# Splitting the held embedding tables: raw copies staged through PSUM for the low-part subtraction

A Trainium2 kernel in raw Bass, reviewed for correctness before it was run.

## The reference

~~~python
import numpy as np
import jax
import jax.numpy as jnp
def _softmax(x, axis=-1):
    return jax.nn.softmax(x, axis=axis)
def _gelu(x):
    return jax.nn.gelu(x, approximate=True)
def _silu(x):
    return jax.nn.silu(x)
def _sigmoid(x):
    return jax.nn.sigmoid(x)
def _layernorm(x, axis=-1, eps=1e-05):
    m = jnp.mean(x, axis=axis, keepdims=True)
    v = jnp.var(x, axis=axis, keepdims=True)
    return (x - m) / jnp.sqrt(v + eps)
def _scatter_add(tgt, idx, src, axis=0):
    return tgt.at[idx].add(src)
def _segment_sum(src, seg, n):
    return jax.ops.segment_sum(src, seg, n)
kernel_name = 'mk_dlrm_tower_d1_rec_r8_1a6e3d'
def setup_inputs(seed: int=0):
    np.random.seed(seed)
    _w = jnp.asarray
    def _rec_inputs():
        import jax
        import jax.numpy as jnp
        _tk = jax.random.key(seed)
        ids = jnp.stack([jax.random.randint(jax.random.fold_in(_tk, 200 + f), (2048,), 0, v, jnp.int32) for f, v in enumerate([1250, 1250, 1000, 1000, 1000, 1000, 1250, 125000, 12500, 1000, 1250, 12500, 1000, 1250, 12500, 1250, 12500, 1000, 12500, 12500, 12500, 1000, 1250, 1250, 1000, 1000])], axis=1)
        tbl_0 = 0.05 * jax.random.normal(jax.random.fold_in(_tk, 500 + 0), (1250, 128), jnp.float32)
        tbl_1 = 0.05 * jax.random.normal(jax.random.fold_in(_tk, 500 + 1), (1250, 128), jnp.float32)
        tbl_2 = 0.05 * jax.random.normal(jax.random.fold_in(_tk, 500 + 2), (1000, 128), jnp.float32)
        tbl_3 = 0.05 * jax.random.normal(jax.random.fold_in(_tk, 500 + 3), (1000, 128), jnp.float32)
        tbl_4 = 0.05 * jax.random.normal(jax.random.fold_in(_tk, 500 + 4), (1000, 128), jnp.float32)
        tbl_5 = 0.05 * jax.random.normal(jax.random.fold_in(_tk, 500 + 5), (1000, 128), jnp.float32)
        tbl_6 = 0.05 * jax.random.normal(jax.random.fold_in(_tk, 500 + 6), (1250, 128), jnp.float32)
        tbl_7 = 0.05 * jax.random.normal(jax.random.fold_in(_tk, 500 + 7), (125000, 128), jnp.float32)
        tbl_8 = 0.05 * jax.random.normal(jax.random.fold_in(_tk, 500 + 8), (12500, 128), jnp.float32)
        tbl_9 = 0.05 * jax.random.normal(jax.random.fold_in(_tk, 500 + 9), (1000, 128), jnp.float32)
        tbl_10 = 0.05 * jax.random.normal(jax.random.fold_in(_tk, 500 + 10), (1250, 128), jnp.float32)
        tbl_11 = 0.05 * jax.random.normal(jax.random.fold_in(_tk, 500 + 11), (12500, 128), jnp.float32)
        tbl_12 = 0.05 * jax.random.normal(jax.random.fold_in(_tk, 500 + 12), (1000, 128), jnp.float32)
        tbl_13 = 0.05 * jax.random.normal(jax.random.fold_in(_tk, 500 + 13), (1250, 128), jnp.float32)
        tbl_14 = 0.05 * jax.random.normal(jax.random.fold_in(_tk, 500 + 14), (12500, 128), jnp.float32)
        tbl_15 = 0.05 * jax.random.normal(jax.random.fold_in(_tk, 500 + 15), (1250, 128), jnp.float32)
        tbl_16 = 0.05 * jax.random.normal(jax.random.fold_in(_tk, 500 + 16), (12500, 128), jnp.float32)
        tbl_17 = 0.05 * jax.random.normal(jax.random.fold_in(_tk, 500 + 17), (1000, 128), jnp.float32)
        tbl_18 = 0.05 * jax.random.normal(jax.random.fold_in(_tk, 500 + 18), (12500, 128), jnp.float32)
        tbl_19 = 0.05 * jax.random.normal(jax.random.fold_in(_tk, 500 + 19), (12500, 128), jnp.float32)
        tbl_20 = 0.05 * jax.random.normal(jax.random.fold_in(_tk, 500 + 20), (12500, 128), jnp.float32)
        tbl_21 = 0.05 * jax.random.normal(jax.random.fold_in(_tk, 500 + 21), (1000, 128), jnp.float32)
        tbl_22 = 0.05 * jax.random.normal(jax.random.fold_in(_tk, 500 + 22), (1250, 128), jnp.float32)
        tbl_23 = 0.05 * jax.random.normal(jax.random.fold_in(_tk, 500 + 23), (1250, 128), jnp.float32)
        tbl_24 = 0.05 * jax.random.normal(jax.random.fold_in(_tk, 500 + 24), (1000, 128), jnp.float32)
        tbl_25 = 0.05 * jax.random.normal(jax.random.fold_in(_tk, 500 + 25), (1000, 128), jnp.float32)
        _rk = jax.random.fold_in(_tk, 7)
        r_dense_x = -0.000514642 + 1.00011 * jax.random.normal(jax.random.fold_in(_rk, 101), (2048, 128), jnp.float32)
        W_top1 = 0.0456912 * jax.random.normal(jax.random.fold_in(_tk, 801), (479, 512), jnp.float32)
        W_top2 = 0.0441942 * jax.random.normal(jax.random.fold_in(_tk, 802), (512, 256), jnp.float32)
        W_top3 = 0.0625 * jax.random.normal(jax.random.fold_in(_tk, 803), (256, 1), jnp.float32)
        b_top1 = jnp.zeros((512,), jnp.float32)
        b_top2 = jnp.zeros((256,), jnp.float32)
        return (r_dense_x, ids, tbl_0, tbl_1, tbl_2, tbl_3, tbl_4, tbl_5, tbl_6, tbl_7, tbl_8, tbl_9, tbl_10, tbl_11, tbl_12, tbl_13, tbl_14, tbl_15, tbl_16, tbl_17, tbl_18, tbl_19, tbl_20, tbl_21, tbl_22, tbl_23, tbl_24, tbl_25, W_top1, b_top1, W_top2, b_top2, W_top3)
    r_dense_x, ids, tbl_0, tbl_1, tbl_2, tbl_3, tbl_4, tbl_5, tbl_6, tbl_7, tbl_8, tbl_9, tbl_10, tbl_11, tbl_12, tbl_13, tbl_14, tbl_15, tbl_16, tbl_17, tbl_18, tbl_19, tbl_20, tbl_21, tbl_22, tbl_23, tbl_24, tbl_25, W_top1, b_top1, W_top2, b_top2, W_top3 = _rec_inputs()
    def _L0_rec_setup():
        import jax, jax.numpy as jnp
        import numpy as np
        F = 26
        D = 128
        B = 2048
        _TRIU_I, _TRIU_J = np.triu_indices(F + 1, k=1)
        _TRIU_I = jnp.asarray(_TRIU_I)
        _TRIU_J = jnp.asarray(_TRIU_J)
        key = jax.random.key(seed)
        k1, k2 = jax.random.split(key)
        sparse_x = jax.random.normal(k1, (B, F, D), dtype=jnp.float32)
        dense_x = jax.random.normal(k2, (B, D), dtype=jnp.float32)
        return {'sparse_x': sparse_x, 'dense_x': dense_x}
    _L0_rec_all = _L0_rec_setup()
    _L0_rec_in = {k: v for k, v in _L0_rec_all.items() if k in ()}
    del _L0_rec_all
    return {'r_dense_x': r_dense_x, 'ids': ids, 'tbl_0': tbl_0, 'tbl_1': tbl_1, 'tbl_2': tbl_2, 'tbl_3': tbl_3, 'tbl_4': tbl_4, 'tbl_5': tbl_5, 'tbl_6': tbl_6, 'tbl_7': tbl_7, 'tbl_8': tbl_8, 'tbl_9': tbl_9, 'tbl_10': tbl_10, 'tbl_11': tbl_11, 'tbl_12': tbl_12, 'tbl_13': tbl_13, 'tbl_14': tbl_14, 'tbl_15': tbl_15, 'tbl_16': tbl_16, 'tbl_17': tbl_17, 'tbl_18': tbl_18, 'tbl_19': tbl_19, 'tbl_20': tbl_20, 'tbl_21': tbl_21, 'tbl_22': tbl_22, 'tbl_23': tbl_23, 'tbl_24': tbl_24, 'tbl_25': tbl_25, 'W_top1': W_top1, 'b_top1': b_top1, 'W_top2': W_top2, 'b_top2': b_top2, 'W_top3': W_top3}
def reference(r_dense_x, ids, tbl_0, tbl_1, tbl_2, tbl_3, tbl_4, tbl_5, tbl_6, tbl_7, tbl_8, tbl_9, tbl_10, tbl_11, tbl_12, tbl_13, tbl_14, tbl_15, tbl_16, tbl_17, tbl_18, tbl_19, tbl_20, tbl_21, tbl_22, tbl_23, tbl_24, tbl_25, W_top1, b_top1, W_top2, b_top2, W_top3):
    import jax
    import jax.numpy as jnp
    def _L0_rec_ref(sparse_x, dense_x):
        import jax, jax.numpy as jnp
        import numpy as np
        F = 26
        D = 128
        B = 2048
        _TRIU_I, _TRIU_J = np.triu_indices(F + 1, k=1)
        _TRIU_I = jnp.asarray(_TRIU_I)
        _TRIU_J = jnp.asarray(_TRIU_J)
        combined = jnp.concatenate([sparse_x, dense_x[:, None, :]], axis=1)
        interact = jnp.einsum('bfd,bgd->bfg', combined, combined)
        return interact[:, _TRIU_I, _TRIU_J]
    e = jnp.stack([tbl_0[ids[:, 0]], tbl_1[ids[:, 1]], tbl_2[ids[:, 2]], tbl_3[ids[:, 3]], tbl_4[ids[:, 4]], tbl_5[ids[:, 5]], tbl_6[ids[:, 6]], tbl_7[ids[:, 7]], tbl_8[ids[:, 8]], tbl_9[ids[:, 9]], tbl_10[ids[:, 10]], tbl_11[ids[:, 11]], tbl_12[ids[:, 12]], tbl_13[ids[:, 13]], tbl_14[ids[:, 14]], tbl_15[ids[:, 15]], tbl_16[ids[:, 16]], tbl_17[ids[:, 17]], tbl_18[ids[:, 18]], tbl_19[ids[:, 19]], tbl_20[ids[:, 20]], tbl_21[ids[:, 21]], tbl_22[ids[:, 22]], tbl_23[ids[:, 23]], tbl_24[ids[:, 24]], tbl_25[ids[:, 25]]], axis=1)
    z = _L0_rec_ref(e, r_dense_x)
    z = z.reshape(z.shape[0], -1)
    h = jnp.concatenate([z, r_dense_x], axis=1)
    h = jnp.maximum(h @ W_top1 + b_top1, 0.0)
    h = jnp.maximum(h @ W_top2 + b_top2, 0.0)
    y = h @ W_top3
    return y
_drawn_inputs = setup_inputs
def setup_inputs(seed=0):
    import zlib
    import numpy as np
    out = dict(_drawn_inputs(seed))
    spreads = {'b_top1': (0.0, 0.1), 'b_top2': (0.0, 0.1)}
    factors = {}
    for name, (base, spread) in spreads.items():
        noise = np.random.default_rng([zlib.crc32(name.encode()), seed]).standard_normal(out[name].shape)
        drawn = base * np.exp(spread * noise) if base else spread * noise
        out[name] = jnp.asarray(drawn.astype(out[name].dtype))
    for name, factor in factors.items():
        out[name] = (out[name] * factor).astype(out[name].dtype)
    return out
~~~

## The kernel before

This version passed the check below.

~~~python
import concourse.bass as bass
from concourse import mybir
from contextlib import ExitStack
import math
def diagonals(features):
    wide = features - 1
    half = wide // 2
    short = (half - 1) // 3
    split = 2 * short + 1
    first = [1, short + 1, split + 1]
    rest = [(half + 1, 0, half), (split, 0, half), (split, half, half)]
    return [[(n * wide, first[c] + n, 0, wide) for n in range(short)] + [(short * wide, *rest[c])] for c in range(3)]
def pairs(features):
    out = []
    for chunk in diagonals(features):
        for _, d, first, rows in chunk:
            for i in range(first, first + rows):
                a, b = i, i + d
                if b >= features:
                    a, b = i + 1, b - features
                out.append((min(a, b), max(a, b)))
    return out
def dlrm_tower_kernel(nc, x_t, ids_g, ids_h, gathered, held, w1, b1, w2, b2, w3, out):
    fp32 = mybir.dt.float32
    f32r = mybir.dt.float32r
    i32 = mybir.dt.int32
    u32 = mybir.dt.uint32
    ALU = mybir.AluOpType
    ACT = mybir.ActivationFunctionType
    UC = x_t.shape[1]
    UNITS, NH = ids_h.shape[0], ids_h.shape[1] // UC
    D = gathered[0].shape[1]
    B = UNITS * UC
    NG = len(gathered)
    F = NG + 1 + NH
    DENSE = NG
    TILE = 128
    UNIT = UC // TILE
    S = 4
    SIDES = 2
    PAIR = S // SIDES
    M = PAIR * F
    SIDE = 128 // SIDES
    FR = F + 1
    ROWS_UP = SIDE * (SIDES - 1) + M + 1
    BANK = 512
    GB = 8
    BATCHES = UC // S // GB
    HALF = BATCHES // UNIT
    GROUPS = UC // S
    PAIRS = F * (F - 1) // 2
    ZC = 3
    ZR = PAIRS // ZC
    CHUNKS = diagonals(F)
    H1, H2 = w1.shape[1], w2.shape[1]
    N1, N2 = H1 // 128, H2 // 128
    HR = held.shape[0]
    HC = held.shape[1] // (NH * D)
    PIECES = 2
    PC = HC // PIECES
    SLOTS = NH
    PER_ROW = 2
    AHEAD = 2
    BANKS = [(f, min(4, NG - f)) for f in range(0, NG, 4)]
    NB = len(BANKS)
    NP = -(-NH // 2)
    RING = 3
    GRING = 2
    assert UNIT == 2 and N1 == 4 and N2 == 2 and NH % 2 == 0
    assert ZC * ZR == PAIRS and HR == 128 and PC * PIECES == HC and NH % PER_ROW == 0 and GB * M <= BANK
    def merged(*spans):
        at = [(start + (end - start) * (n + 0.5) / len(steps), m, n, step)
              for m, (steps, start, end) in enumerate(spans) for n, step in enumerate(steps)]
        return [step for *_, step in sorted(at)]
    HELD_BACK = [("l1", n) for n in range(N1)] + [("l2", n) for n in range(N2)]
    def steps(later, last=False):
        rows = [("rows", w) for w in range(UNIT * NB)]
        tables = [("held", o) for o in range(NH)]
        gram = [("gram", b) for b in range(BATCHES)]
        z = [("z", c) for c in range(ZC)] if later else []
        l1 = [("l1", n) for n in range(N1)] if later and not last else []
        l2 = [("l2", n) for n in range(N2)] + [("weigh", 0)] if later and not last else []
        l3 = [("l3", 0)] if later and not last else []
        following = [("next hot", (o, q)) for o in range(2) for q in range(PIECES)]
        found = []
        for step in merged((rows[:NB], 0.05, 0.8), (tables, 0, 1), ([("dense", 0)], 0.6, 0.8), (z, 0.58, 0.64),
                           (l1, 0.74, 1)):
            found.append(step)
            if step[0] == "held" and step[1] + 2 < NH:
                found += [("hot", (step[1] + 2, q)) for q in range(PIECES)]
        found += merged((rows[NB:], 0, 1), (gram[:HALF], 0.1, 1), (l2, 0, 0.7), (following[:PIECES], 0, 1))
        return found + [("parts", 0)] + merged((gram[HALF:], 0, 1), (l3, 0, 0.1), (following[PIECES:], 0, 1))
    def is_last(j):
        return j == UNITS - 1
    order = steps(False)
    ring = [(kind, k if kind == "rows" else k // 2) for kind, k in order
            if kind == "rows" or (kind == "held" and k % 2 == 0)]
    NE = len(ring)
    place = {bank: e for e, bank in enumerate(ring)}
    copies = [("dense", 0) if kind == "dense" else (kind, k) if kind == "rows" else (kind, k // 2) for kind, k in order
              if kind in ("rows", "dense") or (kind == "held" and k % 2 == 1)]
    def by_vector(kind, k):
        return False
    act_nth = {c: n for n, c in enumerate(c for c in copies if not by_vector(*c))}
    dve_nth = {c: n for n, c in enumerate(c for c in copies if by_vector(*c))}
    NA, NV = len(act_nth), len(dve_nth)
    def products_by_vector(b):
        return False
    GV = sum(products_by_vector(b) for b in range(BATCHES))
    GA = BATCHES - GV
    ctx = ExitStack()
    with ctx:
        placed_at = {}
        def sb(name, shape, dt):
            placed_at[name] = -(-nc.sbuf_base // 32) * 32
            return ctx.enter_context(nc.sbuf_tensor(name, shape, dt))
        def sem(name):
            return ctx.enter_context(nc.semaphore(name))
        gram = sb("gram", [ROWS_UP, PAIR, F, GROUPS], fp32)
        z_h = sb("z_h", [ZR, ZC, UC], f32r)
        z_l = sb("z_l", [ZR, ZC, UC], f32r)
        h1_h = sb("h1_h", [128, N1, UC], f32r)
        h1_x = sb("h1_x", [128, 2, UC], fp32)
        h2 = nc.alloc_sbuf_tensor_at("h2", [128, N2, UC], fp32, offset=placed_at["z_h"])
        y = nc.alloc_sbuf_tensor_at("y", [1, UC], fp32, offset=placed_at["h1_x"])
        def raw_and_low(name, shape, raw_shape=None, raw_name=None):
            low = sb(name, shape, f32r)
            return nc.alloc_sbuf_tensor_at(raw_name or name[:-1] + "raw", raw_shape or shape, fp32,
                                           offset=placed_at[name]), low
        idx = sb("idx", [128, B // TILE, NG], i32)
        emb = sb("emb", [128, UNIT, NG, D], fp32)
        z_raw, h1_l = raw_and_low("h1_l", [128, N1, UC], [ZR, ZC, UC], "z_raw")
        dense = sb("dense", [128, UC], fp32)
        ident = sb("ident", [128, 128], fp32)
        row_ids = sb("row_ids", [HR, HC], i32)
        ids_row = sb("ids_row", [128, SLOTS, UC], i32)
        hot = sb("hot", [HR, 2, HC, UC], f32r)
        late = {}
        late_at = placed_at["hot"]
        for name, shape, dt in (("z_raw", [ZR, ZC, UC], fp32), ("z_h", [ZR, ZC, UC], f32r), ("z_l", [ZR, ZC, UC], f32r),
                                ("den_h", [128, S, GROUPS], f32r), ("den_l", [128, S, GROUPS], f32r),
                                ("weigh", [128, 2, UC], fp32), ("y", [1, UC], fp32)):
            late[name] = nc.alloc_sbuf_tensor_at("late_" + name, shape, dt, offset=late_at)
            late_at += 4 * math.prod(shape[1:])
        assert late_at <= placed_at["hot"] + 4 * 2 * HC * UC
        held_h = sb("held_h", [HR, NH, HC, D], f32r)
        held_raw, held_l = raw_and_low("held_l", [HR, NH, HC, D])
        feat = sb("feat", [128, UC, F], fp32)
        feat_v = feat[:, :, :].rearrange("d b f -> d f b")
        den_h = sb("den_h", [128, S, GROUPS], f32r)
        den_l = sb("den_l", [128, S, GROUPS], f32r)
        w1z_h = sb("w1z_h", [ZR, ZC, H1], f32r)
        w1z_raw, w1z_l = raw_and_low("w1z_l", [ZR, ZC, H1])
        w1d_h = sb("w1d_h", [128, H1], f32r)
        w1d_raw, w1d_l = raw_and_low("w1d_l", [128, H1])
        w2_h = sb("w2_h", [128, N1, H2], f32r)
        w2_raw, w2_l = raw_and_low("w2_l", [128, N1, H2])
        w3_sb = sb("w3_sb", [128, N2], fp32)
        ones = sb("ones", [128, 1], fp32)
        b1_sb = sb("b1_sb", [128, N1], fp32)
        b2_sb = sb("b2_sb", [128, N2], fp32)
        weight_parts = [tuple(w[:, c, :] for w in (w1z_raw, w1z_h, w1z_l)) for c in range(ZC)]
        weight_parts += [tuple(w[:] for w in (w1d_raw, w1d_h, w1d_l))]
        weight_parts += [tuple(w[:, c:c + 2, :] for w in (w2_raw, w2_h, w2_l)) for c in range(0, N1, 2)]
        NW = len(weight_parts)
        products_dram = nc.dram_tensor("products_dram", [2, S, FR, F, GROUPS], fp32)
        def ps(name, shape):
            return ctx.enter_context(nc.psum_tensor(name, shape, fp32))
        ps_feat = ps("ps_feat", [128, RING, BANK])
        ps_gram = ps("ps_gram", [128, GRING, BANK])
        ps_mix = ps("ps_mix", [128, 2, BANK])
        ps_rows = ps("ps_rows", [128, 1, BANK])
        row_nums = ps_rows[0:HR, 0, 0:HC].bitcast(i32)
        first_ids_in = sem("first_ids_in")
        other_ids_in = sem("other_ids_in")
        rows_in = [[sem(f"rows_in{h}_{w}") for w in range(NB)] for h in range(UNIT)]
        ids_row_in = [sem(f"ids_row_in{p}") for p in range(NH // PER_ROW)]
        dense_in = sem("dense_in")
        held_in = [sem(f"held_in{o}") for o in range(NH)]
        weights_in = sem("weights_in")
        small_in = sem("small_in")
        cleared = sem("cleared")
        numbered = sem("numbered")
        rows_numbered = sem("rows_numbered")
        held_high = sem("held_high")
        held_split = sem("held_split")
        w_high = sem("w_high")
        w_split = sem("w_split")
        hot_made = sem("hot_made")
        hot_used = sem("hot_used")
        rows_full = sem("rows_full")
        held_full = sem("held_full")
        act_out = sem("act_out")
        dve_out = sem("dve_out")
        gram_done = sem("gram_done")
        gram_act = sem("gram_act")
        gram_dve = sem("gram_dve")
        gram_stored = sem("gram_stored")
        dense_high = sem("dense_high")
        dense_low = sem("dense_low")
        z_in = [sem(f"z_in{c}") for c in range(ZC)]
        z_high = sem("z_high")
        z_low = sem("z_low")
        l1_done = sem("l1_done")
        h1_full = sem("h1_full")
        h1_high = sem("h1_high")
        h1_low = sem("h1_low")
        l2_done = sem("l2_done")
        h2_made = sem("h2_made")
        first_weighed = sem("first_weighed")
        weighed = sem("weighed")
        l3_done = sem("l3_done")
        y_made = sem("y_made")
        y_out = sem("y_out")
        block = ctx.enter_context(nc.Block())
        def reached(eng, s, value):
            if value > 0:
                eng.wait_ge(s, value)
        def copied_out(eng, i, *bank):
            if bank in dve_nth:
                reached(eng, dve_out, i * NV + dve_nth[bank] + 1)
            else:
                reached(eng, act_out, i * NA + act_nth[bank] + 1)
        last_bank = {("l1", 0): (ps_feat, 0), ("l1", 1): (ps_feat, 1), ("l1", 2): (ps_feat, 2), ("l1", 3): (ps_gram, 0),
                     ("l2", 0): (ps_gram, 1), ("l2", 1): (ps_mix, 1), ("l3", 0): (ps_rows, 0)}
        mix = {("l1", 0): 0, ("l1", 1): 1, ("l1", 2): 0, ("l1", 3): 1, ("l2", 0): 0, ("l2", 1): 1, ("l3", 0): 0}
        def bank_of(j, kind, k):
            bank, slot = last_bank[kind, k] if is_last(j) else (ps_mix, mix[kind, k])
            return bank[:, slot, 0:UC]
        def products_out(eng, nth):
            if nth < 0:
                return
            i, b = nth // BATCHES, nth % BATCHES
            if products_by_vector(b):
                reached(eng, gram_dve, i * GV + sum(products_by_vector(c) for c in range(b + 1)))
            else:
                reached(eng, gram_act, i * GA + sum(not products_by_vector(c) for c in range(b + 1)))
        def products_copy(i, b):
            src = ps_gram[0:ROWS_UP, (i * BATCHES + b) % GRING, 0:GB * M].rearrange("p (g c) -> p c g", g=GB)
            return gram[:, :, :, b * GB:(b + 1) * GB].rearrange("p s j g -> p (s j) g"), src
        def slot_of(i, bank):
            return (i * NE + place[bank]) % RING
        def feature_bank(i, kind, k):
            if kind == "rows":
                h, (first, n) = k // NB, BANKS[k % NB]
                src = ps_feat[:, slot_of(i, (kind, k)), 0:n * TILE].rearrange("d (f b) -> d f b", f=n)
                return src, slice(first, first + n), slice(h * TILE, (h + 1) * TILE)
            if kind == "held":
                src = ps_feat[:, slot_of(i, (kind, k)), 0:2 * UC].rearrange("d (f b) -> d f b", f=2)
                return src, slice(DENSE + 1 + 2 * k, DENSE + 3 + 2 * k), slice(0, UC)
            return dense[:].unsqueeze(1), slice(DENSE, DENSE + 1), slice(0, UC)
        def z_of(j):
            return (late["z_raw"], late["z_h"], late["z_l"]) if is_last(j) else (z_raw, z_h, z_l)
        def dense_of(j):
            return (late["den_h"], late["den_l"]) if is_last(j) else (den_h, den_l)
        def weigh_of(j):
            return late["weigh"] if j == UNITS - 2 else h1_x
        def y_of(j):
            return late["y"] if j == UNITS - 2 else y
        def dense_cols():
            return dense[:].rearrange("d (g s) -> d s g", s=S)
        def load_table(eng, o):
            eng.dma_start(held_raw[:, o, :, :], held[:, o * HC * D:(o + 1) * HC * D].rearrange("p (c d) -> p c d", c=HC)
                          ).then_inc(held_in[o], 16)
        def store_products(eng, i, which):
            for s in which:
                side, within = divmod(s, PAIR)
                row = side * SIDE + within * F
                eng.dma_start(products_dram[i % 2, s, :, :, :], gram[row:row + FR, within, :, :]).then_inc(gram_stored, 16)
        def load_pairs(eng, i, which):
            for c, chunk in enumerate(CHUNKS):
                for p, d, row, rows in chunk[which]:
                    at = (i % 2) * S * FR * F * GROUPS + (row * (F + 1) + d) * GROUPS
                    eng.dma_start(z_of(i)[0][p:p + rows, c, :],
                                  bass.AP(products_dram, at, [[(F + 1) * GROUPS, rows], [FR * F * GROUPS, S], [1, GROUPS]])
                                  ).then_inc(z_in[c], 16)
        @block.sync
        def _(sp):
            def weights():
                for c in range(ZC):
                    sp.dma_start(w1z_raw[:, c, :], w1[c * ZR:(c + 1) * ZR, :]).then_inc(weights_in, 16)
                sp.dma_start(w1d_raw[:], w1[PAIRS:PAIRS + D, :]).then_inc(weights_in, 16)
                sp.dma_start(w2_raw[:], w2.rearrange("(c p) n -> p c n", p=128)).then_inc(weights_in, 16)
                sp.dma_start(w3_sb[:], w3[:, :]).then_inc(small_in, 16)
                sp.dma_start(b1_sb[:], b1[:, :]).then_inc(small_in, 16)
                sp.dma_start(b2_sb[:], b2[:, :]).then_inc(small_in, 16)
            def load_dense(i):
                reached(sp, dense_low, i)
                sp.dma_start(dense[:], x_t[i * D:(i + 1) * D, :]).then_inc(dense_in, 16)
            def load_ids_rows(i, p):
                reached(sp, hot_made, ((i - 1) * NH + (p + 1) * PER_ROW) * PIECES)
                sp.dma_start(ids_row[:, p * PER_ROW:(p + 1) * PER_ROW, :].rearrange("q o b -> q (o b)"),
                             ids_h[i:i + 1, p * PER_ROW * UC:(p + 1) * PER_ROW * UC].to_broadcast([128, PER_ROW * UC])
                             ).then_inc(ids_row_in[p], 16)
            def products_through_dram(i):
                sp.wait_ge(gram_act, (i + 1) * GA)
                reached(sp, gram_dve, (i + 1) * GV)
                store_products(sp, i, range(S // 2) if is_last(i) else range(S))
                sp.wait_ge(gram_stored, (i + 1) * S * 16)
                if is_last(i):
                    sp.wait_ge(hot_used, UNITS * NH)
                else:
                    reached(sp, l2_done, i * N2)
                load_pairs(sp, i, slice(0, 3) if is_last(i) else slice(None))
            def store_y(j):
                sp.wait_ge(y_made, j + 1)
                sp.dma_start(out[:, j * UC:(j + 1) * UC], y_of(j)[:]).then_inc(y_out, 16)
            sp.dma_start(idx[:, 0:UNIT, :], ids_g[:, 0:UNIT, :]).then_inc(first_ids_in, 16)
            load_ids_rows(0, 0)
            sp.wait_ge(held_in[0], 16)
            for o in range(AHEAD, NH):
                if o % PER_ROW == 0:
                    load_ids_rows(0, o // PER_ROW)
                load_table(sp, o)
                if o == AHEAD:
                    sp.dma_start(idx[:, UNIT:, :], ids_g[:, UNIT:, :]).then_inc(other_ids_in, 16)
            load_dense(0)
            for i in range(UNITS):
                if i == 0:
                    weights()
                if not is_last(i):
                    for p in range(NH // PER_ROW):
                        load_ids_rows(i + 1, p)
                    load_dense(i + 1)
                if i > 0 and not is_last(i):
                    store_y(i - 1)
                products_through_dram(i)
            store_y(UNITS - 2)
            store_y(UNITS - 1)
            sp.wait_ge(y_out, 16 * UNITS)
        @block.gpsimd
        def _(pool):
            nc.gpsimd.iota(row_ids[:], pattern=[[1, HC]], base=0, channel_multiplier=HC).then_inc(numbered, 1)
            pool.wait_ge(cleared, 1)
            nc.gpsimd.affine_select(out=ident[:], in_=ident[:], compare_op=ALU.not_equal, fill=1.0, base=0,
                                    pattern=[[-1, 128]], channel_multiplier=1).then_inc(numbered, 1)
            def gather(i):
                for h in range(UNIT):
                    for w, (first, count) in enumerate(BANKS):
                        reached(pool, rows_full, (i - 1) * UNIT * NB + h * NB + w + 1)
                        for f in range(first, first + count):
                            table = gathered[f]
                            pool.indirect_dma_start(
                                emb[:, h, f, :], None, table,
                                bass.IndirectOffsetOnAxis(
                                    ap=idx[:, i * UNIT + h, f:f + 1].bitcast(u32), axis=0),
                            ).then_inc(rows_in[h][w], 16)
            pool.wait_ge(first_ids_in, 16)
            gather(0)
            pool.wait_ge(other_ids_in, 16)
            for i in range(1, UNITS):
                gather(i)
        @block.tensor
        def _(pe):
            def bank_free(i, bank):
                nth = i * NE + place[bank] - RING
                if nth >= 0:
                    copied_out(pe, nth // NE, *ring[nth % NE])
            def rows(i, k):
                h, w = k // NB, k % NB
                first, count = BANKS[w]
                bank_free(i, ("rows", k))
                pe.wait_ge(rows_in[h][w], 16 * count * (i + 1))
                for f in range(count):
                    ins = nc.tensor.transpose(ps_feat[:, slot_of(i, ("rows", k)), f * TILE:(f + 1) * TILE],
                                              emb[:, h, first + f, :], ident[:])
                ins.then_inc(rows_full, 1)
            def table(i, o):
                n = i * NH + o
                if o % 2 == 0:
                    bank_free(i, ("held", o // 2))
                if i == 0:
                    pe.wait_ge(held_split, o + 1)
                dst = ps_feat[:, slot_of(i, ("held", o // 2)), (o % 2) * UC:(o % 2 + 1) * UC]
                for c in range(HC):
                    if c % PC == 0:
                        pe.wait_ge(hot_made, n * PIECES + c // PC + 1)
                    nc.tensor.matmul(dst, held_h[:, o, c, :], hot[:, n % 2, c, :], start=c == 0, stop=False)
                    ins = nc.tensor.matmul(dst, held_l[:, o, c, :], hot[:, n % 2, c, :], start=False, stop=c == HC - 1)
                ins.then_inc(hot_used, 1)
            def products(i, b):
                if b % HALF == 0:
                    h = b // HALF
                    tile = [c for c in copies if c[0] != "rows" or c[1] // NB <= h]
                    for out_of, count, nths in ((act_out, NA, act_nth), (dve_out, NV, dve_nth)):
                        mine = [nths[c] for c in tile if c in nths]
                        if mine:
                            pe.wait_ge(out_of, i * count + max(mine) + 1)
                nth = i * BATCHES + b
                products_out(pe, nth - GRING)
                for g in range(GB):
                    for side in range(SIDES):
                        b0 = (b * GB + g) * S + side * PAIR
                        two = feat[:, b0:b0 + PAIR, :].rearrange("d s f -> d (s f)")
                        ins = nc.tensor.matmul(ps_gram[side * SIDE:side * SIDE + M, nth % GRING, g * M:(g + 1) * M],
                                               two, two, start=True, stop=True)
                ins.then_inc(gram_done, 1)
            def three(w_high, w_low, v_high, v_low):
                return [(w_high, v_high), (w_high, v_low), (w_low, v_high)]
            def l2_terms(k, c):
                n = slice(k * 128, (k + 1) * 128)
                return three(w2_h[:, c, n], w2_l[:, c, n], h1_h[:, c, :], h1_l[:, c, :])
            def l1_chunk(j, k, c):
                n = slice(k * 128, (k + 1) * 128)
                if c == 0:
                    terms = three(w1d_h[:, n], w1d_l[:, n], *(part[:, :, :] for part in dense_of(j)))
                else:
                    terms = three(w1z_h[:, c - 1, n], w1z_l[:, c - 1, n], *(part[:, c - 1, :] for part in z_of(j)[1:]))
                for m, term in enumerate(terms):
                    ins = nc.tensor.matmul(bank_of(j, "l1", k), *term, start=c == 0 and m == 0,
                                           stop=c == ZC and m == 2)
                if c == ZC:
                    ins.then_inc(l1_done, 1)
            def mix_free(j, kind, k):
                if kind == "l1" and k == 0:
                    reached(pe, y_made, j)
                elif kind == "l1" and k == 1:
                    reached(pe, h2_made, j * N2)
                elif kind == "l1":
                    pe.wait_ge(h1_high, j * N1 + k - 1)
                elif kind == "l2":
                    pe.wait_ge(h1_high, j * N1 + 3 + k)
                else:
                    pe.wait_ge(h2_made, j * N2 + 1)
            def later(j, kind, k):
                if not is_last(j):
                    mix_free(j, kind, k)
                if kind == "l1":
                    if k == 0:
                        pe.wait_ge(dense_low, j + 1)
                        pe.wait_ge(w_split, NW)
                    for c in range(ZC + 1):
                        if k == 0 and c > 0:
                            pe.wait_ge(z_low, j * ZC + c)
                        l1_chunk(j, k, c)
                elif kind == "l2":
                    for c in range(N1 - 1):
                        if k == 0:
                            pe.wait_ge(h1_low, j * N1 + c + 1)
                        for m, term in enumerate(l2_terms(k, c)):
                            nc.tensor.matmul(bank_of(j, "l2", k), *term, start=c == 0 and m == 0, stop=False)
                    if k == N2 - 1:
                        pe.wait_ge(h1_low, (j + 1) * N1)
                        for other in range(N2):
                            for m, term in enumerate(l2_terms(other, N1 - 1)):
                                ins = nc.tensor.matmul(bank_of(j, "l2", other), *term, start=False, stop=m == 2)
                            ins.then_inc(l2_done, 1)
                elif kind == "l3" and is_last(j):
                    o = bank_of(j, kind, k)
                    for c in range(N2):
                        pe.wait_ge(h2_made, j * N2 + c + 1)
                        ins = nc.tensor.matmul(o[0:1, :], w3_sb[:, c:c + 1], h2[:, c, :], start=c == 0, stop=c == N2 - 1)
                    ins.then_inc(l3_done, 1)
                elif kind == "l3":
                    pe.wait_ge(weighed, j + 1)
                    nc.tensor.matmul(bank_of(j, kind, k)[0:1, :], ones[:], weigh_of(j)[:, 1, :], start=True, stop=True
                                     ).then_inc(l3_done, 1)
            def unit(i):
                for kind, k in steps(i > 0, is_last(i)):
                    if kind == "rows":
                        rows(i, k)
                    elif kind == "held":
                        table(i, k)
                    elif kind == "gram":
                        products(i, k)
                    elif kind in ("l1", "l2", "l3"):
                        later(i - 1, kind, k)
            pe.wait_ge(numbered, 2)
            pe.wait_ge(cleared, 3)
            unit(0)
            pe.wait_ge(small_in, 48)
            for i in range(1, UNITS):
                unit(i)
            j = UNITS - 1
            for kind, k in HELD_BACK:
                later(j - 1, kind, k)
            products_out(pe, (j + 1) * BATCHES - 1)
            products_out(pe, (j + 1) * BATCHES - 2)
            pe.wait_ge(dense_low, j + 1)
            for n in range(N1):
                l1_chunk(j, n, 0)
            for c in range(ZC):
                pe.wait_ge(z_low, j * ZC + c + 1)
                for n in range(N1):
                    l1_chunk(j, n, c + 1)
            later(j - 1, "l3", 0)
            pe.wait_ge(h2_made, j * N2)
            for n in range(N2):
                later(j, "l2", n)
            later(j, "l3", 0)
        @block.scalar
        def _(act):
            def table_high(o):
                act.wait_ge(held_in[o], 16)
                nc.scalar.copy(held_h[:, o, :, :], held_raw[:, o, :, :]).then_inc(held_high, 1)
            def weights_high(n):
                if n == 0:
                    act.wait_ge(weights_in, 16 * (ZC + 2))
                raw, high, _ = weight_parts[n]
                nc.scalar.copy(high, raw).then_inc(w_high, 1)
            def features(i, kind, k):
                if (kind, k) not in act_nth:
                    return
                if kind == "dense":
                    act.wait_ge(dense_in, 16 * (i + 1))
                    reached(act, gram_done, i * BATCHES)
                elif kind == "rows":
                    act.wait_ge(rows_full, i * UNIT * NB + k + 1)
                else:
                    act.wait_ge(hot_used, i * NH + 2 * k + 2)
                src, f, b = feature_bank(i, kind, k)
                nc.scalar.copy(feat_v[:, f, b], src).then_inc(act_out, 1)
            def dense_part(i):
                if is_last(i):
                    act.wait_ge(hot_used, UNITS * NH)
                else:
                    reached(act, l1_done, i * N1)
                nc.scalar.copy(dense_of(i)[0][:], dense_cols()).then_inc(dense_high, 1)
            def products(i, b):
                if products_by_vector(b):
                    return
                if b < 2:
                    reached(act, gram_stored, i * S * 16)
                act.wait_ge(gram_done, i * BATCHES + b + 1)
                nc.scalar.copy(*products_copy(i, b)).then_inc(gram_act, 1)
            def later(j, kind, k):
                if kind == "z":
                    act.wait_ge(z_in[k], 16 * len(CHUNKS[k]) * (j + 1))
                    if not is_last(j):
                        reached(act, l1_done, j * N1)
                        reached(act, weighed, j)
                    raw, high, _ = z_of(j)
                    nc.scalar.copy(high[:, k, :], raw[:, k, :]).then_inc(z_high, 1)
                elif kind == "l1":
                    act.wait_ge(h1_full, j * N1 + k + 1)
                    nc.scalar.activation(h1_h[:, k, :], bank_of(j, kind, k), ACT.Relu, bias=b1_sb[:, k:k + 1]
                                         ).then_inc(h1_high, 1)
                elif kind == "l2" and k == N2 - 1:
                    for n in range(N2):
                        act.wait_ge(l2_done, j * N2 + n + 1)
                        nc.scalar.activation(h2[:, n, :], bank_of(j, "l2", n), ACT.Relu,
                                             bias=b2_sb[:, n:n + 1]).then_inc(h2_made, 1)
            def unit(i):
                for kind, k in steps(i > 0, is_last(i)):
                    if kind in ("rows", "dense"):
                        features(i, kind, k)
                    elif kind == "held" and k % 2 == 1:
                        features(i, kind, k // 2)
                    elif kind == "gram":
                        products(i, k)
                        if i == 0 and k == 0:
                            for n in range(NW):
                                weights_high(n)
                    elif kind == "parts":
                        dense_part(i)
                    elif kind in ("z", "l1", "l2"):
                        later(i - 1, kind, k)
                    elif kind == "hot" and k[1] == 0 and i == 0 and k[0] + 1 < NH:
                        table_high(k[0] + 1)
            for o in range(AHEAD):
                load_table(act, o)
            act.wait_ge(cleared, 2)
            nc.scalar.copy(h1_x[:, 1, 0:1], ones[:])
            for o in range(3):
                table_high(o)
            unit(0)
            act.wait_ge(small_in, 48)
            for i in range(1, UNITS):
                unit(i)
            act.wait_ge(gram_act, UNITS * GA)
            reached(act, gram_dve, UNITS * GV)
            store_products(act, UNITS - 1, range(S // 2, S))
            for kind, k in HELD_BACK:
                if kind == "l1":
                    later(UNITS - 2, kind, k)
            act.wait_ge(gram_stored, UNITS * S * 16)
            load_pairs(act, UNITS - 1, slice(3, None))
            later(UNITS - 2, "l2", N2 - 1)
            for c in range(ZC):
                later(UNITS - 1, "z", c)
            for n in range(N1):
                later(UNITS - 1, "l1", n)
            later(UNITS - 1, "l2", N2 - 1)
        @block.vector
        def _(dve):
            nc.vector.memset(ident[:], 0.0).then_inc(cleared, 1)
            nc.vector.memset(ones[:], 1.0).then_inc(cleared, 1)
            nc.vector.memset(ps_gram[:], 0.0).then_inc(cleared, 1)
            def table_low(o):
                dve.wait_ge(held_high, o + 1)
                nc.vector.tensor_tensor(held_l[:, o, :, :], held_raw[:, o, :, :], held_h[:, o, :, :].bitcast(fp32),
                                        ALU.subtract).then_inc(held_split, 1)
            def weights_low(n):
                dve.wait_ge(w_high, n + 1)
                raw, high, low = weight_parts[n]
                nc.vector.tensor_tensor(low, raw, high.bitcast(fp32), ALU.subtract).then_inc(w_split, 1)
            def one_hot(i, o, q):
                n = i * NH + o
                if q == 0:
                    dve.wait_ge(ids_row_in[o // PER_ROW], 16 * (i + 1))
                    reached(dve, hot_used, n - 1)
                chunks = slice(q * PC, (q + 1) * PC)
                nc.vector.tensor_tensor(hot[:, n % 2, chunks, :],
                                        bass.AP(ids_row, (n % SLOTS) * UC, [[SLOTS * UC, HR], [0, PC], [1, UC]]),
                                        row_nums[:, chunks].unsqueeze(2).to_broadcast([HR, PC, UC]),
                                        ALU.is_equal).then_inc(hot_made, 1)
            def features(i, kind, k):
                if (kind, k) not in dve_nth:
                    return
                dve.wait_ge(rows_full, i * UNIT * NB + k + 1)
                src, f, b = feature_bank(i, kind, k)
                nc.vector.tensor_copy(feat_v[:, f, b], src).then_inc(dve_out, 1)
            def dense_part(i):
                dve.wait_ge(dense_high, i + 1)
                high, low = dense_of(i)
                nc.vector.tensor_tensor(low[:], dense_cols(), high[:].bitcast(fp32), ALU.subtract
                                        ).then_inc(dense_low, 1)
            def products(i, b):
                if not products_by_vector(b):
                    return
                if b < 2:
                    reached(dve, gram_stored, i * S * 16)
                dve.wait_ge(gram_done, i * BATCHES + b + 1)
                nc.vector.tensor_copy(*products_copy(i, b)).then_inc(gram_dve, 1)
            def weigh(j):
                dve.wait_ge(h2_made, (j + 1) * N2)
                to = weigh_of(j)
                nc.vector.tensor_scalar(to[:, 0, :], h2[:, 0, :], w3_sb[:, 0:1], None, ALU.mult
                                        ).then_inc(first_weighed, 1)
                dve.wait_ge(first_weighed, j + 1)
                nc.vector.scalar_tensor_tensor(to[:, 1, :], h2[:, 1, :], w3_sb[:, 1:2], to[:, 0, :],
                                               ALU.mult, ALU.add).then_inc(weighed, 1)
            def h1_lower(j, k):
                dve.wait_ge(h1_high, j * N1 + k + 1)
                dve.wait_ge(h1_full, j * N1 + k + 1)
                nc.vector.tensor_tensor(h1_l[:, k, :], h1_x[:, k % 2, :], h1_h[:, k, :].bitcast(fp32),
                                        ALU.subtract).then_inc(h1_low, 1)
            def later(j, kind, k):
                if kind == "z":
                    dve.wait_ge(z_high, j * ZC + k + 1)
                    raw, high, low = z_of(j)
                    nc.vector.tensor_tensor(low[:, k, :], raw[:, k, :], high[:, k, :].bitcast(fp32),
                                            ALU.subtract).then_inc(z_low, 1)
                elif kind == "l1":
                    dve.wait_ge(l1_done, j * N1 + k + 1)
                    if k == 0:
                        reached(dve, y_out, 16 * min(j, UNITS - 2))
                    if k >= 2:
                        dve.wait_ge(h1_low, j * N1 + k - 1)
                    nc.vector.tensor_scalar(h1_x[:, k % 2, :], bank_of(j, kind, k), b1_sb[:, k:k + 1], 0.0, ALU.add, ALU.max
                                            ).then_inc(h1_full, 1)
                    if k >= 1:
                        h1_lower(j, k - 1)
                    if k == N1 - 1:
                        h1_lower(j, k)
                elif kind == "weigh":
                    dve.wait_ge(h1_low, (j + 1) * N1)
                    weigh(j)
                elif kind == "l3":
                    dve.wait_ge(l3_done, j + 1)
                    nc.vector.tensor_copy(y_of(j)[:].rearrange("o (g s) -> o s g", s=S),
                                          bank_of(j, kind, k)[0:1, :].rearrange("o (s g) -> o s g", s=S)).then_inc(y_made, 1)
            def unit(i):
                for kind, k in steps(i > 0, is_last(i)):
                    if kind == "hot":
                        if i == 0 and k[1] == 0:
                            table_low(k[0])
                        one_hot(i, *k)
                        if i == 1 and k[1] == PIECES - 1 and k[0] - 2 < NW:
                            weights_low(k[0] - 2)
                    elif kind == "next hot":
                        if not is_last(i):
                            one_hot(i + 1, *k)
                    elif kind in ("rows", "dense"):
                        features(i, kind, k)
                    elif kind == "parts":
                        dense_part(i)
                    elif kind == "gram":
                        products(i, k)
                    elif kind in ("z", "l1", "weigh", "l3"):
                        later(i - 1, kind, k)
            dve.wait_ge(numbered, 1)
            nc.vector.tensor_copy(row_nums, row_ids[:]).then_inc(rows_numbered, 1)
            dve.wait_ge(rows_numbered, 1)
            for o in range(2):
                for q in range(PIECES):
                    one_hot(0, o, q)
                table_low(o)
            unit(0)
            dve.wait_ge(small_in, 48)
            for i in range(1, UNITS):
                unit(i)
            for kind, k in HELD_BACK:
                if kind == "l1":
                    later(UNITS - 2, kind, k)
            for c in range(ZC):
                later(UNITS - 1, "z", c)
            later(UNITS - 2, "weigh", 0)
            for n in range(N1):
                later(UNITS - 1, "l1", n)
            later(UNITS - 2, "l3", 0)
            later(UNITS - 1, "l3", 0)
SAMPLES = 256
HELD = 10
def kernel(**inputs):
    import numpy as _np
    import concourse.bacc as _bacc
    from concourse import mybir as _mybir
    from concourse.bass_utils import run_bass_kernel_spmd as _run
    lay = {name: _np.asarray(a) for name, a in inputs.items()}
    nt = lay["ids"].shape[1]
    fewest = min(lay[f"tbl_{t}"].shape[0] for t in range(nt))
    held = [t for t in range(nt) if lay[f"tbl_{t}"].shape[0] == fewest][:HELD]
    gathered = [t for t in range(nt) if t not in held]
    place = gathered + [nt] + held
    row = {}
    for a in range(nt + 1):
        for b in range(a + 1, nt + 1):
            row[a, b] = len(row)
    order = [row[tuple(sorted((place[a], place[b])))] for a, b in pairs(nt + 1)]
    order += list(range(len(row), lay["W_top1"].shape[0]))
    assert sorted(order) == list(range(lay["W_top1"].shape[0]))
    lay["W_top1"] = lay["W_top1"][order]
    lay["ids_h"] = lay["ids"][:, held].reshape(-1, SAMPLES, HELD).transpose(0, 2, 1).reshape(-1, HELD * SAMPLES)
    short = -fewest % 128
    lay["held"] = _np.concatenate([_np.pad(lay.pop(f"tbl_{t}"), ((0, short), (0, 0))).reshape(128, -1) for t in held], 1)
    lay["ids"] = lay["ids"][:, gathered].reshape(-1, 128, len(gathered)).transpose(1, 0, 2)
    dim = lay["r_dense_x"].shape[1]
    lay["dense_t"] = lay.pop("r_dense_x").reshape(-1, SAMPLES, dim).transpose(0, 2, 1).reshape(-1, SAMPLES)
    for name in ("b_top1", "b_top2", "W_top3"):
        lay[name] = lay[name].reshape(-1, 128).T
    nc = _bacc.Bacc("TRN2", target_bir_lowering=False, num_devices=1)
    arrays, ap = {}, {}
    for name, a in lay.items():
        a = _np.ascontiguousarray(a)
        arrays[f"in_{name}"] = a
        ap[name] = nc.dram_tensor(f"in_{name}", a.shape, _mybir.dt.from_np(a.dtype), kind="ExternalInput").ap()
    rows = lay["ids_h"].shape[0] * SAMPLES
    out = nc.dram_tensor("out_y", (1, rows), _mybir.dt.float32, kind="ExternalOutput").ap()
    dlrm_tower_kernel(nc, ap["dense_t"], ap["ids"], ap["ids_h"], [ap[f"tbl_{t}"] for t in gathered],
                      ap["held"], ap["W_top1"], ap["b_top1"], ap["W_top2"],
                      ap["b_top2"], ap["W_top3"], out)
    r = _run(nc, [arrays], core_ids=[0])
    return r.results[0]["out_y"].reshape(rows, 1)
~~~

## The change

The held tables are split into a high f32r part and a low remainder, and the remainder used to be formed by a VectorE subtraction with two SBUF inputs. From the third table on, ScalarE now also copies the raw table into PSUM, alternating between the two banks of `ps_mix` and the two of `ps_gram`, which are idle early in unit 0. VectorE then subtracts the high part from the PSUM copy, so it has one SBUF input and stays off the read interface it shares with GpSimd, which is busy with gathers. The new semaphore `raw_copied`, the existing `held_split`, ScalarE's wait for `cleared`, raised from 2 to 3, and one extra TensorE wait order the borrowed banks.

~~~diff
--- before.py
+++ after.py
@@ -60,8 +60,9 @@
     PC = HC // PIECES
     SLOTS = NH
     PER_ROW = 2
     AHEAD = 2
+    DIRECT = 2
     BANKS = [(f, min(4, NG - f)) for f in range(0, NG, 4)]
     NB = len(BANKS)
     NP = -(-NH // 2)
     RING = 3
@@ -169,8 +170,9 @@
         ps_feat = ps("ps_feat", [128, RING, BANK])
         ps_gram = ps("ps_gram", [128, GRING, BANK])
         ps_mix = ps("ps_mix", [128, 2, BANK])
         ps_rows = ps("ps_rows", [128, 1, BANK])
+        ps_raw = [banks[0:HR, :, :].rearrange("p n d -> p (n d)") for banks in (ps_mix, ps_gram)]
         row_nums = ps_rows[0:HR, 0, 0:HC].bitcast(i32)
         first_ids_in = sem("first_ids_in")
         other_ids_in = sem("other_ids_in")
         rows_in = [[sem(f"rows_in{h}_{w}") for w in range(NB)] for h in range(UNIT)]
@@ -183,8 +185,9 @@
         numbered = sem("numbered")
         rows_numbered = sem("rows_numbered")
         held_high = sem("held_high")
         held_split = sem("held_split")
+        raw_copied = sem("raw_copied")
         w_high = sem("w_high")
         w_split = sem("w_split")
         hot_made = sem("hot_made")
         hot_used = sem("hot_used")
@@ -379,8 +382,10 @@
                     ins = nc.tensor.matmul(dst, held_l[:, o, c, :], hot[:, n % 2, c, :], start=False, stop=c == HC - 1)
                 ins.then_inc(hot_used, 1)
             def products(i, b):
                 if b % HALF == 0:
+                    if i == 0:
+                        pe.wait_ge(held_split, NH)
                     h = b // HALF
                     tile = [c for c in copies if c[0] != "rows" or c[1] // NB <= h]
                     for out_of, count, nths in ((act_out, NA, act_nth), (dve_out, NV, dve_nth)):
                         mine = [nths[c] for c in tile if c in nths]
@@ -489,8 +494,13 @@
                 later(j, "l2", n)
             later(j, "l3", 0)
         @block.scalar
         def _(act):
+            def table_raw(o):
+                if o - 2 >= DIRECT:
+                    act.wait_ge(held_split, o - 1)
+                act.wait_ge(held_in[o], 16)
+                nc.scalar.copy(ps_raw[o % 2], held_raw[:, o, :, :].rearrange("p c d -> p (c d)")).then_inc(raw_copied, 1)
             def table_high(o):
                 act.wait_ge(held_in[o], 16)
                 nc.scalar.copy(held_h[:, o, :, :], held_raw[:, o, :, :]).then_inc(held_high, 1)
             def weights_high(n):
@@ -556,14 +566,17 @@
                     elif kind in ("z", "l1", "l2"):
                         later(i - 1, kind, k)
                     elif kind == "hot" and k[1] == 0 and i == 0 and k[0] + 1 < NH:
                         table_high(k[0] + 1)
+                        table_raw(k[0] + 1)
             for o in range(AHEAD):
                 load_table(act, o)
-            act.wait_ge(cleared, 2)
+            act.wait_ge(cleared, 3)
             nc.scalar.copy(h1_x[:, 1, 0:1], ones[:])
             for o in range(3):
                 table_high(o)
+                if o >= DIRECT:
+                    table_raw(o)
             unit(0)
             act.wait_ge(small_in, 48)
             for i in range(1, UNITS):
                 unit(i)
@@ -587,10 +600,16 @@
             nc.vector.memset(ones[:], 1.0).then_inc(cleared, 1)
             nc.vector.memset(ps_gram[:], 0.0).then_inc(cleared, 1)
             def table_low(o):
                 dve.wait_ge(held_high, o + 1)
-                nc.vector.tensor_tensor(held_l[:, o, :, :], held_raw[:, o, :, :], held_h[:, o, :, :].bitcast(fp32),
-                                        ALU.subtract).then_inc(held_split, 1)
+                if o < DIRECT:
+                    nc.vector.tensor_tensor(held_l[:, o, :, :], held_raw[:, o, :, :], held_h[:, o, :, :].bitcast(fp32),
+                                            ALU.subtract).then_inc(held_split, 1)
+                else:
+                    dve.wait_ge(raw_copied, o - DIRECT + 1)
+                    nc.vector.tensor_tensor(held_l[:, o, :, :].rearrange("p c d -> p (c d)"), ps_raw[o % 2],
+                                            held_h[:, o, :, :].rearrange("p c d -> p (c d)").bitcast(fp32),
+                                            ALU.subtract).then_inc(held_split, 1)
             def weights_low(n):
                 dve.wait_ge(w_high, n + 1)
                 raw, high, low = weight_parts[n]
                 nc.vector.tensor_tensor(low, raw, high.bitcast(fp32), ALU.subtract).then_inc(w_split, 1)
~~~

## The check

The check is the build for the chip, then a run in the instruction-level simulator with its race detector on. The run must end, and the outputs must be finite and agree with the reference within bounds. The ways it can end:

A. it passes
B. a data race: two accesses to the same memory (SBUF, PSUM or DRAM) that nothing orders, a PSUM bank conflict among them
C. a semaphore race: a wait that different increments can meet, or an increment or clear that is not ordered with a wait and can change what the wait sees
D. deadlock or hang: instructions wait on each other for ever, whether the build finds the cycle, the simulator stops, or the run times out
E. NaN or inf turns up in an output or on the way
F. wrong values: finite, but they differ from the reference by more than the check allows
G. a read of memory that was never written or still holds another tile's data, or an access out of bounds
H. the build refuses the kernel: no space, an operand or instruction that the hardware rules do not allow, or a check of the builder such as low-precision accumulation
I. the chip stops the program with an error

## The review, before the run

Sizes: UC=256, UNITS=8, NH=10, HC=8, D=128, NG=16, F=27, HR=128. One table is HC*D = 1024 fp32 per partition, exactly two 2 KiB banks, so `ps_mix` and `ps_gram` each hold one table. The views add no allocation, and PSUM stays at 3+2+2+1 = 8 banks.

**Counts on `raw_copied`.** ScalarE calls `table_raw(2)` before `unit(0)`. It calls `table_raw(3..9)` at steps `hot (2..8, 0)`, guarded by `k[0] + 1 < NH`. That is 8 increments in table order. `table_low(o)` waits for `o - DIRECT + 1`, which is 1 for o=2 and 8 for o=9. Exact.

**Reuse of a staging slot.** `table_raw(o)` for o≥4 waits for `held_split >= o - 1`, meaning `table_low(o-2)` has finished reading the same slot. Tables 0 and 1 are never staged, so `table_raw(2)` and `table_raw(3)` find their slots free. While ScalarE writes one slot, VectorE reads the other, in different banks. `row_nums` lies in `ps_rows`, a separate bank.

**`ps_gram` memset against ScalarE.** VectorE clears `ps_gram` as the third `cleared` increment. ScalarE now runs `act.wait_ge(cleared, 3)` before its first table copy. Ordered.

**TensorE against the staged data.** TensorE's first `ps_gram` write is `products(0, 0)`, behind `pe.wait_ge(held_split, NH)`. That covers all VectorE reads and, through `raw_copied`, all ScalarE writes. TensorE's first `ps_mix` write is in unit 1, later in the same stream. `table(0, 9)` already waited for `held_split` 10, so the new wait cannot introduce a hang.

**`held_raw` / `held_l` alias.** VectorE overwrites the raw bytes of table o only after `held_high >= o+1` and `raw_copied`. Both ScalarE reads of `held_raw[:, o]` are therefore finished. Both copies wait for `held_in[o]`.

**Deadlock.** This place deserves the least trust, because ScalarE now waits on VectorE and VectorE on ScalarE. At step `hot (o,0)` ScalarE needs `table_low(o-1)`, which VectorE runs at `hot (o-1,0)`. VectorE's `table_low(o)` needs `table_high(o)` and `table_raw(o)`, from `hot (o-1,0)` or the prologue. `one_hot(0,o,0)` needs `hot_used >= o-1`, so TensorE must have done `held o-2`, which comes earlier in `steps`. TensorE's `table(0,o)` needs `table_low(o)` and `hot (o,·)`, both listed before `held o`. Every new edge points to an earlier step of the common order, so there is no cycle. SyncE loads tables 2 to 9 without waiting on any of this.

**Gap rows of `ps_gram`.** The products fill partitions 0–53 and 64–117, but `products_copy` reads 0–118. Rows 54–63 and 118 used to hold zeros and now hold raw values of table 9. These are finite and written. Row 54 or 118 reaches DRAM only as product row 27 of a sample. `diagonals` has at most i=25 and d=13, which wraps to row 26, so row 27 is never loaded. ScalarE reading its own staged bytes is ordered by the chain `raw_copied` → `held_split` → `gram_done`.

**Written-bits.** The Trainium skill's PSUM page says ScalarE and VectorE writes leave them alone. All `ps_gram` products and all first `ps_mix` matmuls use `start=True`, so staged data cannot be accumulated onto.

**Operand rules.** The subtraction has one PSUM input and one SBUF input, within the PSUM page's limit of one PSUM tensor input. The ScalarE output to PSUM is fp32. The access crosses two banks, as the passing `memset(ps_gram[:], 0.0)` already does. The merged shapes are all [128, 1024] and contiguous, and `held_l` is still written as f32r. A small doubt remains over a builder rule on a two-bank ScalarE write.

**Numerics.** The fp32 copy keeps the raw value, so the subtraction gives the same remainder as before.

**Semaphores.** `cleared`, `held_split` and `raw_copied` each have a single incrementing engine and monotone waits.

Chances: A 93%, B 2%, C 0.5%, D 1%, E 0.3%, F 0.7%, G 0.5%, H 1.7%, I 0.3%.

Forecast: A

## The result

The version passed the check. It also gave the right result on a Trainium2 chip.

## An earlier try

An earlier version of this change failed with a data race:

~~~text
PsumBankConflict: PSUM bank conflict (core 0): Activation WRITE(ps_gram) and the earlier DVE WRITE(ps_gram) both use PSUM bank 3, partitions 0-31, and nothing orders them: the earlier instruction is DVE instruction #3 and engine Activation is only synchronized with DVE instructions through #2. Two engines may not access one 2048-byte PSUM bank within the same 32-partition quadrant at the same time, reads included and whether or not their bytes overlap (here partitions 0-127 on DVE and 0-127 on Activation): the bank is one single-ported RAM per partition and the hardware does not arbitrate. On trn2 the NEFF runs to completion and NRT reports TRAINIUM_NC_ERROR_TYPE_PSUM_COLLISION (NRT_EXEC_COMPLETED_WITH_ERR, code 1004), a colliding read can return corrupted data and a colliding Activation or DVE write is mostly dropped; measured for every pairing of a PE write, an Activation read or write and a DVE read or write in one block, clean across quadrants and across banks. Order the two with a semaphore wait, or put them on different banks. (neuron-cc's scheduler fences such pairs, in a pass concourse does not run; Tile serializes the accesses to each PSUM bank.)
[cut]
~~~

From that version to this one:

~~~diff
--- before.py
+++ after.py
@@ -570,7 +570,7 @@
                         table_raw(k[0] + 1)
             for o in range(AHEAD):
                 load_table(act, o)
-            act.wait_ge(cleared, 2)
+            act.wait_ge(cleared, 3)
             nc.scalar.copy(h1_x[:, 1, 0:1], ones[:])
             for o in range(3):
                 table_high(o)
~~~

## Which parts matter

Each of these was run through the same check:

- the change without its part at lines 566 to 592 (from `unit(0)`) of the kernel before: failed with a data race ("RaceCondition: Single-core race (core 0) / WRITE(held_l) without proper synchronization with prior op READ(held_raw_59) which is Activation instruction #8, but this WRITE is only synchronized with Activation instructions through #7. / Prior Instruction I-4902 : ACT TensorCopy wait:S[held_in3]>=16 out=[dt.float32@ps_gram_set:[[1024, 128], [1, 1024]]] in=[dt.float32@held_raw_59_set+3072:[[10240, 128], [1, 1024]]]  update:S[raw_copied]++1")

## Why

**The clearing of `ps_gram`.** VectorE's third instruction, `nc.vector.memset(ps_gram[:], 0.0).then_inc(cleared, 1)`, covers both banks of `ps_gram`. ScalarE's first write there is `table_raw(3)`, since odd tables take `ps_raw[1]`.

In unit 0's step order, `held 0` sits at 0.05 and the first `rows` step at about 0.144. `hot (2, 0)`, which issues `table_raw(3)`, therefore comes before ScalarE's first wait on `rows_full`. That later wait would have inherited the clearing through TensorE's `pe.wait_ge(cleared, 3)`.

`table_raw(3)` also skips the `held_split` wait, because `o - 2 >= DIRECT` is false for 3. Only `act.wait_ge(cleared, 3)` orders the pair. The earlier try waited for 2 and differed in that line alone. It failed on bank 3, the first bank of `ps_gram`, with ScalarE synchronized with VectorE "through #2".

**Overwriting the raw table.** `held_l` lies on the bytes of `held_raw`, so `table_low(o)` destroys what ScalarE copies. ScalarE issues `table_high(o)` and then `table_raw(o)`, so `held_high` covers only the first of these reads. `dve.wait_ge(raw_copied, o - DIRECT + 1)` covers the second.

The run without the part from `unit(0)` to the subtraction kept ScalarE's copies for tables 3 to 9 and returned VectorE to its direct form without this wait. The tool reported a write of `held_l` against ScalarE's read at `held_raw_59_set+3072`, which is 3 × 1024, or table 3. That run removed the copy of table 2 and the whole new branch together, so the wait alone was not tested.

**Counts.** `table_raw` runs for table 2 before `unit(0)` and for tables 3 to 9 at `hot (2, 0)` to `hot (8, 0)`, making 8 increments. `table_low(9)` waits for 8. If the prologue's copy alone were dropped, `table_low(2)` would read a `ps_mix` that was never written and `table_low(9)` would wait for an eighth increment that never comes (not run).

**Reuse of a slot.** `table_raw(4)` waits for `held_split` 3, which is `table_low(2)`, the previous reader of `ps_mix`. A wait of `o - 2` would let ScalarE write while VectorE still reads (not run).

**Waits in both directions.** ScalarE at `hot (o, 0)` issues `table_raw(o + 1)`, which from `o = 3` on waits for `table_low(o - 1)`; VectorE issues that one hot step earlier. VectorE at `hot (o, 0)` issues `table_low(o)`, which needs `table_raw(o)`, issued by ScalarE one hot step earlier or in the prologue. Each wait points backwards, and the run ended.

**TensorE taking the banks back.** In unit 0, `products` waits for `held_split` to reach `NH`. `table(0, 9)`, earlier in TensorE's order, already waits for 10, so by the code the added wait repeats an existing order. No run without it is shown. TensorE first writes `ps_mix` in unit 1.

**Leftover data.** The products and the first matmul of each `ps_mix` group use `start=True`, so staged values are not accumulated onto. Rows 54 and 118 keep values of table 9. They can reach `products_dram` only as row 27 of a sample, which no load of `diagonals` touches.

The evidence does not settle whether the change makes the kernel faster; no timing is shown.

## On a chip

The simulator shows that the bank accesses are ordered but not what a two-bank ScalarE write does on silicon; this version also gave the right result on a Trainium2 chip. For versions lacking such an order, the Trainium skill's PSUM page says that reads near the edge of a collision can be wrong without the error being raised, so one clean chip run would not replace the race check.

## The review in hindsight

The forecast was right. Two steps decided it. One was "ScalarE now runs `act.wait_ge(cleared, 3)` before its first table copy", and the earlier try shows that this line separates a pass from a bank conflict. The other was "VectorE overwrites the raw bytes of table o only after `held_high >= o+1` and `raw_copied`", whose importance the run with a part left out bears out.

The deadlock argument also held. It compared the hot steps of both engines rather than only matching counts.

One detail is inexact. The review says "`diagonals` has at most i=25 and d=13", but `rest[0]` is `(half + 1, 0, half)`, which gives d=14. There i is at most 12, so i+d is at most 26 and nothing wraps. The conclusion that row 27 is never loaded stands.

## What to carry to other kernels

When an idle PSUM bank is borrowed as scratch, list every earlier access to it by another engine, reads and an initial memset included, and check that the new engine is ordered after that instruction itself and not only after the one before. When a second reader of a buffer is added, find every write that aliases those bytes: a semaphore raised by the first read does not cover a second read issued after it. By the Trainium skill's PSUM page, the order between two engines in PSUM must hold per bank and 32-partition quadrant, whether or not the bytes overlap.
